# Four attention layers followed by a SiLU state scan and residual output

A Trainium2 kernel in raw Bass, and a series of changes to it. Each change is traced through the code, then its result is given.

The batch of 32 is handled in `GROUPS` = 8 passes of `G` = 4 sequences. While the main stream computes layer 0 for group g, the side stream computes layers 1 to 3 for group g - 1, and on each compute engine `interleave` merges the steps of the two streams. The tensor engine writes PSUM banks and increments `filled`; the Scalar or Vector engine evacuates them and increments `emptied`; Pool prepares residuals, masked queries and the reciprocal roots of the norms. Waits are cumulative: `i.at(each, n)` is g * each + n, so a semaphore needs exactly `each` increments per pass. After the passes, the tensor and Scalar engines alternate over 127 scan steps, and Vector copies nine groups of output rows from PSUM.

## The inputs

The reference program's inputs, by name, type and shape:

~~~text
x: float32 [32, 128, 128]
ctx_1024: float32 [32, 128, 128]
itok_BxS2_4_31999: int32 [32, 128]
ctxb_2048x64: float32 [32, 128, 64]
mask_BxS2_bf1: bool [32, 128]
mask_BxS_ik0: int32 [32, 128]
L0_xattn_sa_wq: float32 [128, 1024]
L0_xattn_sa_bq: float32 [1024]
L0_xattn_sa_wk: float32 [128, 1024]
L0_xattn_sa_bk: float32 [1024]
L0_xattn_sa_wv: float32 [128, 1024]
L0_xattn_sa_bv: float32 [1024]
L0_xattn_sa_wo: float32 [1024, 128]
L0_xattn_sa_bo: float32 [128]
L0_xattn_ca_wq: float32 [128, 1024]
L0_xattn_ca_bq: float32 [1024]
L0_xattn_ca_wk: float32 [128, 1024]
L0_xattn_ca_bk: float32 [1024]
L0_xattn_ca_wv: float32 [128, 1024]
L0_xattn_ca_bv: float32 [1024]
L0_xattn_ca_wo: float32 [1024, 128]
L0_xattn_ca_bo: float32 [128]
L0_xattn_ffn_w1: float32 [128, 512]
L0_xattn_ffn_b1: float32 [512]
L0_xattn_ffn_w2: float32 [512, 128]
L0_xattn_ffn_b2: float32 [128]
L0_xattn_ln1_g: float32 [128]
L0_xattn_ln1_b: float32 [128]
L0_xattn_ln2_g: float32 [128]
L0_xattn_ln2_b: float32 [128]
L0_xattn_ln3_g: float32 [128]
L0_xattn_ln3_b: float32 [128]
L1_xattn_Wq: float32 [128, 128]
L1_xattn_bq: float32 [128]
L1_xattn_Wk: float32 [128, 128]
L1_xattn_bk: float32 [128]
L1_xattn_Wv: float32 [128, 128]
L1_xattn_bv: float32 [128]
L2_xattn_e_wq: float32 [128, 128]
L2_xattn_e_wk: float32 [128, 128]
L2_xattn_e_wv: float32 [128, 128]
L2_xattn_e_wm: float32 [128, 128]
L2_xattn_e_w1: float32 [128, 256]
L2_xattn_e_w2: float32 [256, 128]
L2_xattn_e_g1: float32 [128]
L2_xattn_e_b1: float32 [128]
L2_xattn_e_g2: float32 [128]
L2_xattn_e_b2: float32 [128]
L2_xattn_d_wq0: float32 [128, 128]
L2_xattn_d_wk0: float32 [128, 128]
L2_xattn_d_wv0: float32 [128, 128]
L2_xattn_d_wm0: float32 [128, 128]
L2_xattn_d_wq1: float32 [128, 128]
L2_xattn_d_wk1: float32 [128, 128]
L2_xattn_d_wv1: float32 [128, 128]
L2_xattn_d_wm1: float32 [128, 128]
L2_xattn_d_w1: float32 [128, 256]
L2_xattn_d_w2: float32 [256, 128]
L2_xattn_d_g0: float32 [128]
L2_xattn_d_b0: float32 [128]
L2_xattn_d_g1: float32 [128]
L2_xattn_d_b1: float32 [128]
L2_xattn_d_g2: float32 [128]
L2_xattn_d_b2: float32 [128]
L3_xattn_A: float32 [64, 64]
L3_xattn_Bmat: float32 [128, 64]
L3_xattn_Cmat: float32 [64, 128]
L3_xattn_W_in: float32 [128, 128]
L3_xattn_b_in: float32 [128]
L3_xattn_W_qkv: float32 [384, 128]
L3_xattn_b_qkv: float32 [384]
L3_xattn_W_o: float32 [128, 128]
L3_xattn_b_o: float32 [128]
L3_xattn_W_prog: float32 [128, 64]
L3_xattn_b_prog: float32 [128]
L3_xattn_g1: float32 [128]
L3_xattn_beta1: float32 [128]
L3_xattn_g2: float32 [128]
L3_xattn_beta2: float32 [128]
~~~

## The kernel

This version passes the check below. Parts that the changes do not touch are left out, as marked.

~~~python
from contextlib import ExitStack
import numpy as np
import concourse.bass as bass
from concourse import mybir
F32 = mybir.dt.float32
BF16 = mybir.dt.bfloat16
I32 = mybir.dt.int32
U8 = mybir.dt.uint8
ALU = mybir.AluOpType
ACT = mybir.ActivationFunctionType
AX = mybir.AxisListType
B, T, E = 32, 128, 128
G = 4
GROUPS = B // G
GT = G * T
H0, D0 = 16, 64
C0 = H0 * D0 // 128
H1, D1 = 16, 8
H2, D2 = 8, 16
H3, D3 = 8, 16
FC0 = 4
FC2 = 2
NS = 64
NP = 64
BIG = 2.0 ** 100
SMALL = {"l1": (H1 // 4, D1 + 1), "l3": (H3 // 4, D3 + 1)}
SMALL_UNITS = G * (H1 + H3) // 4
UNITS = C0 * G // 2
# ... lines 29 to 55 left out
MAIN_STEPS = main_steps()
NO_FILL = ("scale", "norm")
IDLE = 1
SIDE_PACE = ([8] * (2 + IDLE) + [4] * (SMALL["l1"][0] * G + 2) + [3] * 37
             + [4] * (SMALL["l3"][0] * G + 2) + [4] * 7)
SIDE_STEPS = len(SIDE_PACE)
SETUP_STEPS = 9
# ... lines 63 to 102 left out
    def attention(tag):
        per = SMALL[tag][0]
        for u in range(per * G + 2):
            if u >= 2 and (u - 1) % per == 0:
                order.append(((tag, "o", (u - 2) // per), 7, "D"))
            if 1 <= u <= per * G:
                order.append(((tag, "t", u - 1), 6, "AD"[u % 2]))
            if u < per * G:
                order.append(((tag, "s", u), 5, "A"))
# ... lines 112 to 127 left out
MAIN, SIDE = Stream(main_fills()), Stream(side_fills())
MAIN_LN = ("ln1", "ln2", "ln3")
SIDE_LN = ("en", "enf", "d0", "d1", "d1f", "b3", "x3", "z3")
RESIDUALS = ("en", "enf", "d0", "d1", "d1f")
COLUMNS = ("L0_xattn_sa_bo", "L0_xattn_ca_bo", "L0_xattn_ffn_b2", "L0_xattn_sa_bq", "L0_xattn_sa_bk",
           "L0_xattn_ca_bq", "L0_xattn_ca_bk", "L0_xattn_ffn_b1")
VECTORS = ("L0_xattn_ln1_g", "L0_xattn_ln1_b", "L0_xattn_ln2_g", "L0_xattn_ln2_b", "L0_xattn_ln3_g",
# ... lines 135 to 138 left out
COLUMN_WIDTH = {n: {"bo": 1, "b2": 1, "b1": FC0}.get(n[-2:], C0) for n in COLUMNS}
COLUMN_WIDTH["L3_xattn_b_qkv"] = 3
COLUMN_WIDTH.update({n: 1 for n in VECTORS})
COLUMN_AT, NCOLS = {}, 0
# ... lines 143 to 145 left out
GB = {"ln1": ("L0_xattn_ln1_g", "L0_xattn_ln1_b"), "ln2": ("L0_xattn_ln2_g", "L0_xattn_ln2_b"),
# ... lines 147 to 151 left out
SQUARES = ("L2_xattn_e_wq", "L2_xattn_e_wk", "L2_xattn_e_wv", "L2_xattn_e_wm", "L2_xattn_d_wq0",
# ... lines 153 to 155 left out
TURNED = (("L1_xattn_Wq", 128, 128, 0), ("L1_xattn_Wk", 128, 128, 0), ("L1_xattn_Wv", 128, 128, 0),
# ... lines 157 to 159 left out
TURN = {(n, r0): k for k, (n, _, _, r0) in enumerate(TURNED)}
MAIN_VSTEPS = 43
SIDE_VSTEPS = 41
SETUP_FIRST = 8
SETUP_VSTEPS = 18
FINAL_STEPS = 4
FINAL_BLOCKS = T // FINAL_STEPS
FINAL_GROUPS = [(n, 4) for n in range(0, FINAL_BLOCKS - 4, 4)] + [(FINAL_BLOCKS - 4, 3), (FINAL_BLOCKS - 1, 1)]
class Pass:
    def __init__(self, g):
        self.g = g
    def at(self, each, n):
        return self.g * each + n
def interleave(main, side, pace=SIDE_PACE):
    taken, due = 0, 0
    for n, _ in enumerate(main):
        while side is not None and taken < len(pace) and due * len(MAIN_STEPS) < (n + 1) * sum(pace):
            next(side)
            due += pace[taken]
            taken += 1
    assert side is None or next(side, "end") == "end"
def alone(stream):
    return sum(1 for _ in stream)
def build_program(nc, I, out):
    with ExitStack() as ctx:
        def sb(name, shape, dt=F32):
            return ctx.enter_context(nc.sbuf_tensor(name, shape, dt))
        def sem(name):
            return ctx.enter_context(nc.semaphore(name))
        ps = ctx.enter_context(nc.psum_tensor("ps", [128, 8, 512], F32))
        ident = sb("ident", [128, 128])
        ident_h = sb("ident_h", [128, 128], BF16)
        causal = sb("causal", [128, 128], BF16)
        head16 = sb("head16", [128, 8])
        head8 = sb("head8", [128, 16])
        quad8 = sb("quad8", [128, 4])
        quad16 = sb("quad16", [128, 4])
        quad8_b = sb("quad8_b", [128, 4])
        quad16_b = sb("quad16_b", [128, 4])
        mean_col = sb("mean_col", [128, 1])
        minus_half = sb("minus_half", [128, G])
        w_qkv = {t: sb(f"w_qkv_{t}", [128, 3, H0 * D0]) for t in ("sa", "ca")}
        w_o = {t: sb(f"w_o_{t}", [128, C0, E]) for t in ("sa", "ca")}
        bv_all = {t: sb(f"bv_all_{t}", [128, H0 * D0]) for t in ("sa", "ca")}
        w_f1 = sb("w_f1", [128, FC0 * 128])
        w_f2 = sb("w_f2", [128, FC0, E])
        w_sq = sb("w_sq", [128, len(SQUARES), 128])
        w_l2f1 = {b: sb(f"w_l2f1_{b}", [128, FC2 * 128]) for b in ("en", "d1")}
        w_l2f2 = {b: sb(f"w_l2f2_{b}", [128, FC2, E]) for b in ("en", "d1")}
        turned = sb("turned", [128, len(TURNED), 128])
        w_b = sb("w_b", [128, 2 * NS])
# ... lines 211 to 298 left out
        max_ready = {MAIN: sem("max_ready_main"), SIDE: sem("max_ready_side")}
        scaled = sem("scaled")
        stats_ready = {MAIN: sem("stats_ready_main"), SIDE: sem("stats_ready_side")}
        rstd_ready = {MAIN: sem("rstd_ready_main"), SIDE: sem("rstd_ready_side")}
        queries_ready = sem("queries_ready")
        keys_ready = sem("keys_ready")
        neg_ready = sem("neg_ready")
        exp_ready = sem("exp_ready")
        residual_ready = sem("residual_ready")
        main_residual_ready = sem("main_residual_ready")
        scan_mm = sem("scan_mm")
        scan_silu = sem("scan_silu")
        fin_mm = sem("fin_mm")
        fin_copy = sem("fin_copy")
        stored = sem("stored")
        block = ctx.enter_context(nc.Block())
        def v1(name):
            return cols[name]
        def bank(st, name):
            return ps[:, st.bank[name], :]
        def wait_filled(eng, i, st, name):
            eng.wait_ge(filled[st], i.at(st.fills, st.fill[name]))
        def wait_emptied(eng, i, st, name):
            by = st.by[name]
            eng.wait_ge(emptied[st, by], i.at(st.total[by], st.rank[name]))
        def head_of(item, h):
            c, b0 = item[2] // 2, 2 * (item[2] % 2)
            part = slice(64 * h, 64 * h + 64)
            return (headsT[part, c, b0 * T:(b0 + 2) * T].rearrange("p (b q) -> p b q", b=2),
                    bank(MAIN, item)[part, :].rearrange("p (b h q) -> p b h q", b=2, h=2)[:, :, h, :])
        def wait_all_emptied(eng, i, st, names):
            last = {}
            for name in names:
                by = st.by[name]
                last[by] = max(last.get(by, 0), st.rank[name])
            for by, rank in last.items():
                eng.wait_ge(emptied[st, by], i.at(st.total[by], rank))
        def passes(eng, main, side, setup):
            interleave(main(Pass(0)), setup, [1] * SETUP_STEPS)
            for g in range(1, GROUPS):
                interleave(main(Pass(g)), side(Pass(g - 1)))
            assert alone(side(Pass(GROUPS - 1))) == SIDE_STEPS
# ... lines 341 to 343 left out
            def load(s, n, dst, src):
                sp.dma_start(dst, src).then_inc(s, 16)
                n[0] += 16
            def load_inputs(g):
                for dst, name in ((x_in, "x"), (c_in, "ctx_1024")):
                    sp.dma_start(dst[:, :, :], I[name][g * G:g * G + G, :, :].rearrange("g t e -> t g e")).then_inc(group_in, 16)
            def load_valid(g):
                m = I["mask_BxS2_bf1"].rearrange("b t -> (b t)")[g * GT:g * GT + GT].partition_broadcast(128)
                sp.dma_start(valid_in[:, :], m).then_inc(group_in, 16)
            def load_skip(g):
                m = I["mask_BxS_ik0"].rearrange("b t -> (b t)")[g * GT:g * GT + GT].partition_broadcast(128)
                sp.dma_start(skip_in[:, :], m).then_inc(skip_loaded, 16)
# ... lines 356 to 399 left out
        def _(pool):
            P = nc.gpsimd
            step = [0]
            def link(ins):
                step[0] += 1
                ins.then_inc(consts_ready, 1)
                pool.wait_ge(consts_ready, step[0])
            def select(m, op, fill, base, pattern, mult):
                link(P.affine_select(out=m, in_=m, compare_op=op, fill=fill, base=base, pattern=pattern,
                                     channel_multiplier=mult))
            def band(m, n, width):
                link(P.memset(m, 1.0))
                select(m, ALU.is_ge, 0.0, 0, [[-width, n]], 1)
                select(m, ALU.is_ge, 0.0, width - 1, [[width, n]], -1)
# ... lines 414 to 428 left out
            n_const[0] = step[0]
            def carry_wait(n):
                P.tensor_tensor(pool_scratch[:, n:n + 1], minus_half[:, 0:1], minus_half[:, 0:1], ALU.mult)
            def root(i, st, tag, slot):
                tags = MAIN_LN if st is MAIN else SIDE_LN
                pool.wait_ge(stats_ready[st], i.at(len(tags), tags.index(tag) + 1))
                P.tensor_tensor(rstd[:, slot, :], var_eps[:, slot, :], minus_half[:, :], ALU.pow).then_inc(rstd_ready[st], 1)
            def main(i):
                kept = {("in", 0): ("a", "sa_bo"), ("ln1", "n"): ("b", "ca_bo"), ("ln2", "n"): ("a", "ffn_b2")}
                for step in MAIN_STEPS:
                    for item in step:
                        if item[1] == "y":
                            root(i, MAIN, item[0], 0)
                        if item in kept:
                            x, bias = kept[item]
                            wait_emptied(pool, i, MAIN, item)
                            carry_wait(5 + [*kept].index(item))
                            P.tensor_scalar(main_residual[:, :], xT[x][:, :], v1("L0_xattn_" + bias), None,
                                            ALU.add).then_inc(main_residual_ready, 1)
                    yield
            def side(i):
                def keep_residual(k, src, b):
                    carry_wait(3 + k)
                    P.tensor_scalar(residual[:, :], src, v1(b), None, ALU.add).then_inc(residual_ready, 1)
                pool.wait_ge(handed, i.at(1, 1))
                yield
                carry_wait(2)
                P.tensor_scalar(c2T[:, :], c_side[:, :], 2.0, None, ALU.mult).then_inc(keys_ready, 1)
                wait_emptied(pool, i, SIDE, ("l1", "q"))
                P.tensor_tensor(x_bias[:, :].rearrange("p (g r) -> p g r", g=G),
                                x_side[:, :].rearrange("p (g r) -> p g r", g=G),
                                l1_bv[:, :].unsqueeze(1).broadcast_to([128, G, 128]), ALU.add)
                P.tensor_tensor(qT[:, :], neg_q, attend[:, :], ALU.mult).then_inc(queries_ready, 1)
                yield
                for _ in range(IDLE):
                    yield
                for _ in range(SMALL["l1"][0] * G + 2):
                    yield
                for blk in ("en", "d0", "d1"):
                    if blk == "en":
                        pool.wait_ge(keys_ready, i.at(1, 1))
                        wait_emptied(pool, i, SIDE, ("l1", "o", G - 1))
                        keep_residual(0, c2T[:, :], GB["en"][1])
                    elif blk == "d0":
                        wait_emptied(pool, i, SIDE, ("enf", "n"))
                        keep_residual(1, x1T[:, :], GB["d0"][1])
                    else:
                        wait_emptied(pool, i, SIDE, ("d0", "n"))
                        keep_residual(2, x_side[:, :], GB["d1"][1])
                    for _ in range(6):
                        yield
                    root(i, SIDE, blk, 1)
                    yield
                    yield
                    if blk != "d0":
                        src = encT if blk == "en" else x1T
                        wait_emptied(pool, i, SIDE, (blk, "n"))
                        keep_residual(3 + (blk == "d1"), src[:, :], GB[blk + "f"][1])
                        yield
                        root(i, SIDE, blk + "f", 1)
                        yield
                        yield
                        yield
                root(i, SIDE, "b3", 1)
                root(i, SIDE, "x3", 2)
                yield
                yield
                yield
                yield
                yield
                for _ in range(SMALL["l3"][0] * G + 2):
                    yield
                yield
                yield
                root(i, SIDE, "z3", 1)
                yield
                yield
                yield
                yield
                yield
            passes(pool, main, side, None)
        @block.tensor
        def _(pe):
            mm = nc.tensor.matmul
            pe.wait_ge(consts_ready, n_const[0])
            pe.wait_ge(loaded_first, n_first[0])
            nc.tensor.transpose(ps[:, 5, 0:NCOLS], col_rows[:, :], ident[0:NCOLS, 0:NCOLS]).then_inc(setup_filled, 1)
            def turn4(st, name, src):
                for b in range(G):
                    last = nc.tensor.transpose(bank(st, name)[:, b * 128:b * 128 + 128], src(b), ident[:, :])
                last.then_inc(filled[st], 1)
            def one(st, name, lhs, rhs):
                mm(bank(st, name)[0:lhs.shape[-1], :], lhs, rhs, start=True, stop=True).then_inc(filled[st], 1)
            def sums(st, tag, terms):
                for b in range(G):
                    dst = bank(st, (tag, "y"))[:, b * 128:b * 128 + 128]
                    todo = list(terms(b))
                    for n, (l, r) in enumerate(todo):
                        last = mm(dst, l, r, start=(n == 0), stop=(n == len(todo) - 1))
                last.then_inc(filled[st], 1)
            def norm_turn(i, st, tag, slot):
                wait_emptied(pe, i, st, (tag, "y"))
                turn4(st, (tag, "n"), lambda b: normed[slot][:, b, :])
            def token(x, b):
                return x[:, b * T:b * T + T]
            def before_filling(i, item, *needed):
                held = [MAIN.before[item]] if MAIN.before[item] is not None else []
                wait_all_emptied(pe, i, MAIN, held + list(needed))
            def project(i, item):
                tag, kind, n = item[:3]
                x = {"sa": xT["a"], "ca": xT["b"] if kind == "q" else cT}[tag]
                if item == ("ca", "v", 0, 0):
                    pe.wait_ge(loaded_ca, n_ca[0])
                needed = {("sa", "k", 0): [("in", 0), ("in", 1)], ("ca", "q", 0): [("ln1", "n")]}
                before_filling(i, item, *needed.get(item, []))
                if kind == "v":
                    one(MAIN, item, token(x, item[3]), w_qkv[tag][:, 2, n * 512:n * 512 + 512])
                else:
                    one(MAIN, item, w_qkv[tag][:, "qk".index(kind), n * 128:n * 128 + 128], x[:, :])
            def scores(i, item):
# ... lines 549 to 556 left out
                mm(bank(MAIN, item), ident_h[:, :], mask.unsqueeze(2).broadcast_to([128, 2, 2, T]),
                   start=False, stop=True, skip_group_check=True).then_inc(filled[MAIN], 1)
            def turn(i, item):
                tag, _, u = item
                before_filling(i, item)
                pe.wait_ge(scaled, i.at(2 * UNITS, u + 1 + (0 if tag == "sa" else UNITS)))
                for h in range(4):
                    last = nc.tensor.transpose(bank(MAIN, item)[:, h * 128:h * 128 + 128],
                                               probs[:, u % 3, h * 128:h * 128 + 128], ident[:, :])
                last.then_inc(filled[MAIN], 1)
            def outputs(i, item):
                tag, _, u = item
                c, b0 = u // 2, 2 * (u % 2)
                first_use = [(tag, "v", c // 4, b) for b in range(G)] if u % (UNITS // 2) == 0 else []
                before_filling(i, item, (tag, "t", u), *first_use)
                for n in range(2):
                    last = mm(bank(MAIN, item)[:, n * 256:n * 256 + 256],
                              values[:, c // 4, b0 + n, (c % 4) * 128:(c % 4) * 128 + 128],
                              probsT[:, u % 2, n * 256:n * 256 + 256], start=True, stop=True)
                last.then_inc(filled[MAIN], 1)
# ... lines 577 to 614 left out
            def attention_small(i, tag, value):
                per, d1 = SMALL[tag]
                features = 128 // per
                for s in range(per * G + 2):
                    if s >= 2:
                        u = s - 2
                        b, q = u // per, u % per
                        wait_emptied(pe, i, SIDE, (tag, "t", u))
                        if q == 0 and b:
                            wait_emptied(pe, i, SIDE, (tag, "o", b - 1))
                        for h in range(4):
                            at = (q * 4 + h) * d1
                            last = mm(bank(SIDE, (tag, "o", b))[:, at:at + d1], s_probsT[:, u % 2, h * 128:h * 128 + 128],
                                      value[:, b, q * 4 + h, :], start=True, stop=True)
                        if q == per - 1:
                            last.then_inc(filled[SIDE], 1)
                    if 1 <= s <= per * G:
                        u = s - 1
                        wait_emptied(pe, i, SIDE, (tag, "s", u))
                        if u:
                            wait_emptied(pe, i, SIDE, (tag, "t", u - 1))
                        for h in range(4):
                            last = nc.tensor.transpose(bank(SIDE, (tag, "t", u))[:, h * 128:h * 128 + 128],
                                                       s_probs[:, u % 2, h * 128:h * 128 + 128], ident[:, :])
                        last.then_inc(filled[SIDE], 1)
                    if s < per * G:
                        b, q = s // per, s % per
                        part = slice(features * q, features * q + features)
                        mm(bank(SIDE, (tag, "s", s)), qT[part, b * T:b * T + T],
                           kx[part, :, b * T:b * T + T], start=True, stop=True).then_inc(filled[SIDE], 1)
                    yield
                wait_emptied(pe, i, SIDE, (tag, "o", G - 1))
            def token_values(name, src, w):
                for b in range(G):
                    last = mm(bank(SIDE, name)[:, b * 128:b * 128 + 128], token(src, b), w, start=True, stop=True)
                last.then_inc(filled[SIDE], 1)
            def wT(n, r0=0):
                return turned[:, TURN[n, r0], :]
            def side(i):
                pe.wait_ge(handed, i.at(1, 1))
                one(SIDE, ("l1", "q"), wT("L1_xattn_Wq"), x_side[:, :])
                one(SIDE, ("l1", "k"), wT("L1_xattn_Wk"), c_side[:, :])
                token_values(("l1", "v"), c_side, wT("L1_xattn_Wv"))
                yield
                yield
                for _ in range(IDLE):
                    yield
                pe.wait_ge(queries_ready, i.at(1, 1))
                wait_emptied(pe, i, SIDE, ("l1", "k"))
                wait_emptied(pe, i, SIDE, ("l1", "v"))
                yield from attention_small(i, "l1", l1v)
                for blk, q_src, kv_src in (("en", c2T, c2T), ("d0", x1T, x1T), ("d1", x_side, encT)):
                    def w(k):
                        return w_sq[:, SQUARES.index(L2W[blk].format(k)), :]
                    if blk == "d1":
                        wait_emptied(pe, i, SIDE, ("d0", "n"))
                    one(SIDE, (blk, "q"), w("q"), q_src[:, :])
                    for k in "kv":
                        for b in range(G):
                            last = mm(bank(SIDE, (blk, k))[:, b * 128:b * 128 + 128], token(kv_src, b), w(k),
                                      start=True, stop=True)
                        last.then_inc(filled[SIDE], 1)
                    yield
# ... lines 678 to 719 left out
                turn4(SIDE, ("x3", "y"), lambda b: token(x_side, b))
                yield
                yield
                norm_turn(i, SIDE, "b3", 1)
                norm_turn(i, SIDE, "x3", 2)
                yield
                wait_emptied(pe, i, SIDE, ("x3", "n"))
                one(SIDE, ("l3", "q"), wT("L3_xattn_W_qkv"), l3x)
                one(SIDE, ("l3", "k"), wT("L3_xattn_W_qkv", 128), l3b)
                token_values(("l3", "v"), l3b, wT("L3_xattn_W_qkv", 256))
                yield
                yield
                wait_emptied(pe, i, SIDE, ("l3", "k"))
                wait_emptied(pe, i, SIDE, ("l3", "v"))
                wait_emptied(pe, i, SIDE, ("l3", "q"))
                yield from attention_small(i, "l3", l3v)
                turn4(SIDE, ("l3", "ot"), lambda b: token(tok, b))
                yield
                wait_emptied(pe, i, SIDE, ("l3", "ot"))
                one(SIDE, ("l3", "x"), wT("L3_xattn_W_o"), tokT[:, :])
                yield
                wait_emptied(pe, i, SIDE, ("l3", "x"))
                turn4(SIDE, ("z3", "y"), lambda b: token(x1T, b))
                yield
                yield
# ... lines 745 to 753 left out
            def setup_side():
# ... lines 755 to 768 left out
                mm(ps[:, 6, 0:B], turned[0:NP, TURN["L3_xattn_W_prog", 0], :], prog_mean, start=True, stop=True)
                mm(ps[:, 7, 0:1], wT("L3_xattn_W_o"), qkvb[:, 2:3], start=True, stop=True).then_inc(setup_filled, 1)
                yield
                pe.wait_ge(setup_emptied, 3)
# ... lines 773 to 775 left out
            def scan_step(k):
                if k > 1:
                    pe.wait_ge(scan_silu, k - 1)
                mm(ps[:, k % 2, 0:B], aT, scan_in[:, k - 1, :], start=True, stop=True).then_inc(scan_mm, 1)
            def final_rows(x, j):
                return x[:, j * FINAL_STEPS:(j + 1) * FINAL_STEPS, :].rearrange("p t b -> p (t b)")
            def final_bank(j):
                n = max(n for n, (first, _) in enumerate(FINAL_GROUPS) if first <= j)
                at = (j - FINAL_GROUPS[n][0]) * E
                return n, ps[:, 2 + n % 2, at:at + E]
            def final_states(j):
                n, dst = final_bank(j)
                if j == FINAL_GROUPS[n][0] and n >= 2:
                    pe.wait_ge(fin_copy, n - 1)
                mm(dst, final_rows(scan_in, j), w_c[:, :], start=True, stop=False)
            def final_residual(j):
                n, dst = final_bank(j)
                last = mm(dst, final_rows(x2_all, j), ident[:, :], start=False, stop=True, is_transpose=True)
                if j == sum(FINAL_GROUPS[n]) - 1:
                    last.then_inc(fin_mm, 1)
            def keep_busy(width):
                mm(ps[:, 5, 0:width], ident_h[:, :], mask_ca[:, :, :].rearrange("p g t -> p (g t)")[:, 0:width],
                   start=True, stop=True)
            for k in range(1, T):
                scan_step(k)
                if k >= FINAL_STEPS and k % FINAL_STEPS == 0:
                    final_states(k // FINAL_STEPS - 1)
                elif k >= FINAL_STEPS and k % FINAL_STEPS == 1:
                    final_residual(k // FINAL_STEPS - 1)
                    keep_busy(256)
                else:
                    keep_busy(512)
            pe.wait_ge(scan_silu, T - 1)
            final_states(FINAL_BLOCKS - 1)
            final_residual(FINAL_BLOCKS - 1)
        @block.scalar
        def _(act):
            A = nc.scalar.activation
            act.wait_ge(setup_step, SETUP_FIRST)
            def take(i, st, name, dst, fn, view=None, width=512, **kw):
                wait_filled(act, i, st, name)
                s = bank(st, name)[:, 0:width]
                A(dst, view(s) if view else s, fn, **kw).then_inc(emptied[st, "A"], 1)
            def exps(i, st, tag, before, u, src_max, dst, sums=None):
                act.wait_ge(max_ready[st], i.at(2 * UNITS if st is MAIN else SMALL_UNITS, before + u + 1))
                for h in range(4):
                    last = A(dst[:, u % dst.shape[1], h * 128:h * 128 + 128], bank(st, (tag, "s", u))[:, h * 128:h * 128 + 128],
                             ACT.Exp, bias=src_max[:, u % 2, h:h + 1], scale=1.0,
                             **({} if sums is None else {"accum_out": sums[:, u % 3, h:h + 1]}))
                last.then_inc(emptied[st, "A"], 1)
            def main(i):
                for step in MAIN_STEPS:
                    for item in step:
# ... lines 829 to 840 left out
                        elif kind == "k":
                            c = item[2]
                            wait_filled(act, i, MAIN, item)
                            for h in range(2):
                                rows_of = slice(64 * h, 64 * h + 64)
                                last = A(keys[rows_of, c % 2, h, :], bank(MAIN, item)[rows_of, :], ACT.Identity,
                                         bias=cols[f"L0_xattn_{tag}_bk"][rows_of, c:c + 1], scale=1.0)
                            last.then_inc(emptied[MAIN, "A"], 1)
                        elif kind == "s":
                            exps(i, MAIN, tag, 0 if tag == "sa" else UNITS, item[2], neg_max, probs, prob_sums)
                        elif kind == "o":
                            wait_filled(act, i, MAIN, item)
                            for h in range(2):
                                dst, src = head_of(item, h)
                                last = A(dst, src, ACT.Copy)
                            last.then_inc(emptied[MAIN, "A"], 1)
                        elif kind == "t":
                            take(i, MAIN, item, probsT[:, item[2] % 2, :], ACT.Copy)
                    yield
            def attention_small(i, tag, before):
                units = SMALL[tag][0] * G
                for s in range(units + 2):
                    if 1 <= s <= units and SIDE.by[tag, "t", s - 1] == "A":
                        take(i, SIDE, (tag, "t", s - 1), s_probsT[:, (s - 1) % 2, :], ACT.Copy)
                    if s < units:
                        exps(i, SIDE, tag, before, s, s_max, s_probs)
                    yield
            def spread(i, name, fn, quad, quad_b):
                wait_filled(act, i, SIDE, name)
                for j in range(4):
                    last = A(kx[:, j, :], bank(SIDE, name), fn, bias=quad_b[:, j:j + 1], scale=quad[:, j:j + 1])
                last.then_inc(emptied[SIDE, "A"], 1)
            def side(i):
                spread(i, ("l1", "k"), ACT.Relu, quad8, quad8_b)
                yield
                yield
                for _ in range(IDLE):
                    yield
                yield from attention_small(i, "l1", 0)
                for n, blk in enumerate(("en", "d0", "d1")):
                    for m in range(2):
                        act.wait_ge(neg_ready, i.at(6, 2 * n + m + 1))
                        A(expn[m], neg[m], ACT.Exp).then_inc(exp_ready, 1)
                    take(i, SIDE, (blk, "v"), l2v[:, :, 0:128], ACT.Copy,
                         view=lambda s: s.rearrange("p (g n) -> p g n", g=G))
                    for _ in range(4):
                        yield
                    take(i, SIDE, (blk, "ot"), tokT[:, :], ACT.Copy)
                    yield
                    yield
                    yield
                    yield
                    if blk != "d0":
                        for c in range(FC2):
                            take(i, SIDE, (blk, "f", c), l2h[:, c, :], ACT.Relu)
                        yield
                        yield
                        yield
                        yield
                yield
                yield
                yield
                spread(i, ("l3", "k"), ACT.Identity, quad16, quad16_b)
                take(i, SIDE, ("l3", "v"), l3v[:, :, :, 0:D3], ACT.Copy,
                     view=lambda s: s.rearrange("p (g h d) -> p g h d", g=G, h=H3))
                yield
                yield
                yield from attention_small(i, "l3", SMALL["l1"][0] * G)
                take(i, SIDE, ("l3", "ot"), tokT[:, :], ACT.Copy)
                yield
                yield
                yield
                yield
                yield
                take(i, SIDE, ("l3", "z"), zT, ACT.Identity, bias=v1("L3_xattn_b_in"), scale=1.0)
                yield
                yield
            passes(act, main, side, None)
            for k in range(1, T):
                act.wait_ge(scan_mm, k)
                A(states[:, k, :], ps[0:NS, k % 2, 0:B], ACT.Silu).then_inc(scan_silu, 1)
        @block.vector
        def _(dve):
            V = nc.vector
            count = {setup_step: 0, main_step: 0, side_step: 0}
            each = {setup_step: SETUP_VSTEPS, main_step: MAIN_VSTEPS, side_step: SIDE_VSTEPS}
            def link(i, s, ins):
                count[s] += 1
                ins.then_inc(s, 1)
                dve.wait_ge(s, i.at(each[s], count[s]))
# ... lines 931 to 942 left out
            def setup_side():
                for _ in range(SETUP_STEPS - 3):
                    yield
                dve.wait_ge(setup_filled, 2)
                for k, (n, r, c, r0) in enumerate(TURNED):
                    link(once, setup_step, V.tensor_copy(turned[0:c, k, 0:r],
                                                         ps[0:c, 5 + k // 4, (k % 4) * 128:(k % 4) * 128 + r]))
                V.memset(turned[:, TURN["L3_xattn_A", 0], NS:128], 0.0).then_inc(setup_emptied, 1)
                yield
                dve.wait_ge(setup_filled, 3)
                V.tensor_copy(prog_mean, ps[0:NP, 5, 0:B]).then_inc(setup_emptied, 1)
                yield
                dve.wait_ge(setup_filled, 4)
                V.tensor_scalar(mod[:, :], ps[:, 6, 0:B], v1("L3_xattn_b_prog"), None, ALU.add)
                V.tensor_scalar(l1_neg_bv[:, :], l1_bv[:, :], -1.0, None, ALU.mult)
                V.tensor_scalar(quad8_b[:, :], quad8[:, :], v1("L1_xattn_bk"), None, ALU.mult)
                V.tensor_scalar(quad16_b[:, :], quad16[:, :], qkvb[:, 1:2], None, ALU.mult)
                V.tensor_scalar(l3_bo[:, :], ps[:, 7, 0:1], v1("L3_xattn_b_o"), None, ALU.add).then_inc(setup_emptied, 1)
                yield
            def take(i, st, name, fn):
                wait_filled(dve, i, st, name)
                fn(bank(st, name)).then_inc(emptied[st, "D"], 1)
            def maxes(i, st, tag, u, dst):
                wait_filled(dve, i, st, (tag, "s", u))
                V.tensor_reduce(dst[:, u % 2, :], bank(st, (tag, "s", u)).rearrange(
                    "p (h k) -> p h k", h=4), AX.X, ALU.max, negate=True).then_inc(max_ready[st], 1)
            def moments(i, st, tag, slot, step):
                wait_filled(dve, i, st, (tag, "y"))
                for b in range(G):
                    last = V.bn_stats(stats[:, slot, b, :], bank(st, (tag, "y"))[:, b * 128:b * 128 + 128])
                link(i, step, last)
                V.memset(scratch[:, 0:1], 0.0)
                for b in range(G):
                    last = V.bn_aggr(meanvar[:, slot, b, :], stats[:, slot, b, :])
                link(i, step, last)
                V.tensor_scalar(var_eps[:, slot, :].unsqueeze(2), meanvar[:, slot, :, 1:2], 1e-12 if st is MAIN else 1e-5,
                                None, ALU.add).then_inc(stats_ready[st], 1)
            def normalise(i, st, tag, slot):
                tags = MAIN_LN if st is MAIN else SIDE_LN
                dve.wait_ge(rstd_ready[st], i.at(len(tags), tags.index(tag) + 1))
                for b in range(G):
                    last = V.tensor_scalar(normed[slot][:, b, :], bank(st, (tag, "y"))[:, b * 128:b * 128 + 128],
                                           meanvar[:, slot, b, 0:1], rstd[:, slot, b:b + 1], ALU.subtract, ALU.mult)
                last.then_inc(emptied[st, "D"], 1)
            def gain(i, st, tag, dst):
                g, b = (v1(n) for n in GB[tag])
                if tag in RESIDUALS:
                    dve.wait_ge(residual_ready, i.at(len(RESIDUALS), RESIDUALS.index(tag) + 1))
                    take(i, st, (tag, "n"), lambda s: V.scalar_tensor_tensor(
                        out=dst, in0=s, scalar=g, in1=residual[:, :], op0=ALU.mult, op1=ALU.add))
                else:
                    take(i, st, (tag, "n"), lambda s: V.tensor_scalar(dst, s, g, b, ALU.mult, ALU.add))
# ... lines 995 to 1018 left out
            def main(i):
                count[main_step] = 0
                make_masks(i)
                for step in MAIN_STEPS:
                    for item in step:
# ... lines 1024 to 1037 left out
                        elif kind == "k":
                            c = item[2]
                            wait_filled(dve, i, MAIN, item)
                            for h in range(2):
                                rows_of = slice(64 * h, 64 * h + 64)
                                last = V.tensor_scalar(keys[rows_of, c % 2, h, :], bank(MAIN, item)[rows_of, :],
                                                       cols[f"L0_xattn_{tag}_bk"][rows_of, c:c + 1], None, ALU.add)
                            last.then_inc(emptied[MAIN, "D"], 1)
                        elif kind == "v":
                            o, b = item[2:]
# ... lines 1048 to 1053 left out
                        elif kind == "o":
                            wait_filled(dve, i, MAIN, item)
                            for h in range(2):
                                dst, src = head_of(item, h)
                                last = V.tensor_copy(dst, src)
                            last.then_inc(emptied[MAIN, "D"], 1)
                        elif kind == "y":
                            moments(i, MAIN, tag, 0, main_step)
# ... lines 1062 to 1067 left out
            def hand_over(i):
                wait_emptied(dve, i, MAIN, ("ln3", "n"))
                V.tensor_scalar(x_side[:, :], xT["b"][:, :], 1.0, None, ALU.mult)
                V.tensor_scalar(c_side[:, :], cT[:, :], 1.0, None, ALU.mult)
                dve.wait_ge(skip_loaded, i.at(16, 16))
                V.tensor_scalar(attend[:, :], skip_in[:, :], 0.0, D1 ** -0.5, ALU.not_equal, ALU.mult).then_inc(handed, 1)
            def attention_small(i, tag):
                per, d1 = SMALL[tag]
                n, d = 4 * per, d1 - 1
                for s in range(per * G + 2):
                    if s >= 2 and (s - 1) % per == 0:
                        b = (s - 2) // per
                        wait_filled(dve, i, SIDE, (tag, "o", b))
                        o = bank(SIDE, (tag, "o", b))[:, 0:n * d1].rearrange("p (h d) -> p h d", d=d1)
                        link(i, side_step, V.reciprocal(s_inv[:, b % 2, 0:n].unsqueeze(2), o[:, :, d:d1]))
                        at = slice(b * T, b * T + T)
                        last = V.tensor_tensor(tok[:, at].rearrange("p (h d) -> p h d", d=d), o[:, :, 0:d],
                                               s_inv[:, b % 2, 0:n].unsqueeze(2).broadcast_to([128, n, d]), ALU.mult)
                        if tag == "l1":
                            link(i, side_step, last)
                            last = V.tensor_tensor(x1T[:, at], tok[:, at], x_bias[:, at], ALU.add)
                        last.then_inc(emptied[SIDE, "D"], 1)
                    if 1 <= s <= per * G and SIDE.by[tag, "t", s - 1] == "D":
                        take(i, SIDE, (tag, "t", s - 1), lambda x: V.tensor_copy(
                            s_probsT[:, (s - 1) % 2, :], x))
                    if s < per * G:
                        maxes(i, SIDE, tag, s, s_max)
                    yield
            def side(i):
                count[side_step] = 0
                wait_filled(dve, i, SIDE, ("l1", "q"))
                dve.wait_ge(handed, i.at(1, 1))
                V.tensor_scalar(neg_q, bank(SIDE, ("l1", "q")), v1("L1_xattn_bq"), 0.0, ALU.add, ALU.max).then_inc(emptied[SIDE, "D"], 1)
                take(i, SIDE, ("l1", "v"), lambda s: V.tensor_tensor(
                    l1v[:, :, :, 0:D1], s.rearrange("p (g h d) -> p g h d", g=G, h=H1),
# ... lines 1103 to 1108 left out
                for n, blk in enumerate(("en", "d0", "d1")):
                    both = (((blk, "q"), qT[:, :]), ((blk, "k"), l2k[:, :]))
                    for m, (name, _) in enumerate(both):
                        wait_filled(dve, i, SIDE, name)
                        V.tensor_scalar(neg[m], bank(SIDE, name), 0.0, None, ALU.min).then_inc(neg_ready, 1)
                    yield
                    for m, (name, dst) in enumerate(both):
                        dve.wait_ge(exp_ready, i.at(6, 2 * n + m + 1))
                        V.scalar_tensor_tensor(out=dst, in0=bank(SIDE, name), scalar=0.0, in1=expn[m],
                                               op0=ALU.max, op1=ALU.add).then_inc(emptied[SIDE, "D"], 1)
                    yield
                    for m in range(2):
# ... lines 1121 to 1127 left out
                        V.tensor_tensor(kvb[:, 2 * m:2 * m + 2, 128:136], s[:, :, 128:129].broadcast_to([128, 2, 8]),
                                        head16[:, :].unsqueeze(1).broadcast_to([128, 2, 8]), ALU.mult).then_inc(emptied[SIDE, "D"], 1)
                    yield
                    for m in range(2):
# ... lines 1132 to 1137 left out
                        V.tensor_tensor(tok[:, 2 * m * 128:2 * m * 128 + 256].rearrange("p (g h d) -> p g h d", g=2, d=D2),
                                        s[:, :, 0:128].rearrange("p g (h d) -> p g h d", d=D2),
                                        z.unsqueeze(3).broadcast_to([128, 2, H2, D2]), ALU.mult).then_inc(emptied[SIDE, "D"], 1)
                    yield
                    yield
# ... lines 1143 to 1180 left out
                def group(n):
                    return slice(i.g * n, i.g * n + n)
# ... lines 1183 to 1196 left out
            for n, (first, blocks) in enumerate(FINAL_GROUPS):
                dve.wait_ge(fin_mm, n + 1)
                V.tensor_copy(fin_rows[:, first // 4, (first % 4) * E:(first % 4 + blocks) * E],
                              ps[:, 2 + n % 2, 0:blocks * E]).then_inc(fin_copy, 1)
def kernel(**inputs):
    import concourse.bacc as _bacc
# ... lines 1203 to 1205 left out
    for name, a in inputs.items():
# ... lines 1207 to 1212 left out
        aps[name] = nc.dram_tensor(f"in_{name}", a.shape, mybir.dt.from_np(a.dtype), kind="ExternalInput").ap()
    out = nc.dram_tensor("out_0", (B, T, E), F32, kind="ExternalOutput").ap()
# ... lines 1215 to 1218 left out
~~~

## The check

Each version is built for the chip and then run in the instruction-level simulator with its race detector on. The run must end, and the outputs must be finite and agree with the reference within bounds. A version can fail by a data race (a PSUM bank conflict among them), a semaphore race, a deadlock, NaN or inf, wrong values, a read of memory that it has not written, or a refusal by the build. The simulator fills memory that was never written with NaN and refuses most reads of bytes that still belong to an earlier tile.

## Change 1, to the kernel above

~~~diff
--- before.py
+++ after.py
@@ -194,8 +194,6 @@
         head8 = sb("head8", [128, 16])
         quad8 = sb("quad8", [128, 4])
         quad16 = sb("quad16", [128, 4])
-        quad8_b = sb("quad8_b", [128, 4])
-        quad16_b = sb("quad16_b", [128, 4])
         mean_col = sb("mean_col", [128, 1])
         minus_half = sb("minus_half", [128, G])
         w_qkv = {t: sb(f"w_qkv_{t}", [128, 3, H0 * D0]) for t in ("sa", "ca")}
@@ -447,6 +445,12 @@
                                             ALU.add).then_inc(main_residual_ready, 1)
                     yield
             def side(i):
+                def spread(n, name, quad):
+                    wait_emptied(pool, i, SIDE, name)
+                    carry_wait(n)
+                    for j in range(4):
+                        last = P.tensor_scalar(kx[:, j, :], k0[:, :], quad[:, j:j + 1], None, ALU.mult)
+                    last.then_inc(keys_ready, 1)
                 def keep_residual(k, src, b):
                     carry_wait(3 + k)
                     P.tensor_scalar(residual[:, :], src, v1(b), None, ALU.add).then_inc(residual_ready, 1)
@@ -459,6 +463,7 @@
                                 x_side[:, :].rearrange("p (g r) -> p g r", g=G),
                                 l1_bv[:, :].unsqueeze(1).broadcast_to([128, G, 128]), ALU.add)
                 P.tensor_tensor(qT[:, :], neg_q, attend[:, :], ALU.mult).then_inc(queries_ready, 1)
+                spread(0, ("l1", "k"), quad8)
                 yield
                 for _ in range(IDLE):
                     yield
@@ -466,7 +471,7 @@
                     yield
                 for blk in ("en", "d0", "d1"):
                     if blk == "en":
-                        pool.wait_ge(keys_ready, i.at(1, 1))
+                        pool.wait_ge(keys_ready, i.at(3, 1))
                         wait_emptied(pool, i, SIDE, ("l1", "o", G - 1))
                         keep_residual(0, c2T[:, :], GB["en"][1])
                     elif blk == "d0":
@@ -495,6 +500,7 @@
                 yield
                 yield
                 yield
+                spread(1, ("l3", "k"), quad16)
                 yield
                 for _ in range(SMALL["l3"][0] * G + 2):
                     yield
@@ -660,7 +666,7 @@
                 for _ in range(IDLE):
                     yield
                 pe.wait_ge(queries_ready, i.at(1, 1))
-                wait_emptied(pe, i, SIDE, ("l1", "k"))
+                pe.wait_ge(keys_ready, i.at(3, 2))
                 wait_emptied(pe, i, SIDE, ("l1", "v"))
                 yield from attention_small(i, "l1", l1v)
                 for blk, q_src, kv_src in (("en", c2T, c2T), ("d0", x1T, x1T), ("d1", x_side, encT)):
@@ -802,9 +808,6 @@
                     final_states(k // FINAL_STEPS - 1)
                 elif k >= FINAL_STEPS and k % FINAL_STEPS == 1:
                     final_residual(k // FINAL_STEPS - 1)
-                    keep_busy(256)
-                else:
-                    keep_busy(512)
             pe.wait_ge(scan_silu, T - 1)
             final_states(FINAL_BLOCKS - 1)
             final_residual(FINAL_BLOCKS - 1)
@@ -865,13 +868,8 @@
                     if s < units:
                         exps(i, SIDE, tag, before, s, s_max, s_probs)
                     yield
-            def spread(i, name, fn, quad, quad_b):
-                wait_filled(act, i, SIDE, name)
-                for j in range(4):
-                    last = A(kx[:, j, :], bank(SIDE, name), fn, bias=quad_b[:, j:j + 1], scale=quad[:, j:j + 1])
-                last.then_inc(emptied[SIDE, "A"], 1)
             def side(i):
-                spread(i, ("l1", "k"), ACT.Relu, quad8, quad8_b)
+                take(i, SIDE, ("l1", "k"), k0[:, :], ACT.Relu, bias=v1("L1_xattn_bk"), scale=1.0)
                 yield
                 yield
                 for _ in range(IDLE):
@@ -900,7 +898,7 @@
                 yield
                 yield
                 yield
-                spread(i, ("l3", "k"), ACT.Identity, quad16, quad16_b)
+                take(i, SIDE, ("l3", "k"), k0[:, :], ACT.Identity, bias=qkvb[:, 1:2], scale=1.0)
                 take(i, SIDE, ("l3", "v"), l3v[:, :, :, 0:D3], ACT.Copy,
                      view=lambda s: s.rearrange("p (g h d) -> p g h d", g=G, h=H3))
                 yield
@@ -955,8 +953,6 @@
                 dve.wait_ge(setup_filled, 4)
                 V.tensor_scalar(mod[:, :], ps[:, 6, 0:B], v1("L3_xattn_b_prog"), None, ALU.add)
                 V.tensor_scalar(l1_neg_bv[:, :], l1_bv[:, :], -1.0, None, ALU.mult)
-                V.tensor_scalar(quad8_b[:, :], quad8[:, :], v1("L1_xattn_bk"), None, ALU.mult)
-                V.tensor_scalar(quad16_b[:, :], quad16[:, :], qkvb[:, 1:2], None, ALU.mult)
                 V.tensor_scalar(l3_bo[:, :], ps[:, 7, 0:1], v1("L3_xattn_b_o"), None, ALU.add).then_inc(setup_emptied, 1)
                 yield
             def take(i, st, name, fn):
~~~

The key spreading moves to a Pool `spread` from `k0` into `kx`, counted on `keys_ready`; the bias products and the `keep_busy` calls are removed. Two things are to be checked: whether the tensor engine's waits before `attention_small` for `"l3"` cover Pool's second `spread` into `kx`, and whether the `keys_ready` thresholds match three increments per pass.

Pool's `spread(1, ("l3", "k"), quad16)` passes `wait_emptied(pool, i, SIDE, name)`, then issues four writes of `kx[:, j, :]`, the last incrementing `keys_ready`. The `emptied` increment it waits for comes from the Scalar engine's `take` of `("l3", "k")`, which writes `k0`. Before layer 3 the tensor engine keeps `wait_emptied(pe, i, SIDE, ("l3", "k"))` and the like for `"v"` and `"q"`; these count Scalar or Vector evacuations, never a Pool write. One Scalar increment thus lets Pool start on `kx[:, 0, :]` and satisfies the tensor engine's key wait. The first layer-3 score matmul, with `features` = 64, reads partitions 0 to 63 of `kx` for all four j. No line orders that read after Pool's writes.

Pool increments `keys_ready` after `c2T`, after `spread(0, ...)` and after `spread(1, ...)`, three per pass. Pool's `i.at(3, 1)` is 3g + 1 and the tensor engine's `i.at(3, 2)` is 3g + 2, so both thresholds match. Increment 3g + 3, the one for layer 3's keys, is not awaited before the read. The access to `kx` is a data race.

Verdict: it fails with a data race.

Result: the version failed with a data race.

~~~text
RaceCondition: Single-core race (core 0)
READ(kx) without proper synchronization with prior op WRITE(kx) which is Pool instruction #66, but this READ is only synchronized with Pool instructions through #64.
Prior Instruction I-340 :  PL TensorScalarPtr out=[dt.float32@kx_set:[[2048, 128], [1, 512]]] in=[dt.float32@s_probsT_set:[[1024, 128], [1, 512]], dt.float32@quad16_set:[[4, 128], [1, 1]]] op0=AluOpType.mult reverse0=False op1=AluOpType.bypass reverse1=False apply_transpose=False is_tensor_scalar_addr=False is_scalar_tensor_tensor=False is_tensor_tensor_scan=False negate_second_output=False 
[cut]
~~~

## Change 2, to the kernel above

~~~diff
--- before.py
+++ after.py
@@ -194,8 +194,6 @@
         head8 = sb("head8", [128, 16])
         quad8 = sb("quad8", [128, 4])
         quad16 = sb("quad16", [128, 4])
-        quad8_b = sb("quad8_b", [128, 4])
-        quad16_b = sb("quad16_b", [128, 4])
         mean_col = sb("mean_col", [128, 1])
         minus_half = sb("minus_half", [128, G])
         w_qkv = {t: sb(f"w_qkv_{t}", [128, 3, H0 * D0]) for t in ("sa", "ca")}
@@ -447,6 +445,12 @@
                                             ALU.add).then_inc(main_residual_ready, 1)
                     yield
             def side(i):
+                def spread(n, name, quad):
+                    wait_emptied(pool, i, SIDE, name)
+                    carry_wait(n)
+                    for j in range(4):
+                        last = P.tensor_scalar(kx[:, j, :], k0[:, :], quad[:, j:j + 1], None, ALU.mult)
+                    last.then_inc(keys_ready, 1)
                 def keep_residual(k, src, b):
                     carry_wait(3 + k)
                     P.tensor_scalar(residual[:, :], src, v1(b), None, ALU.add).then_inc(residual_ready, 1)
@@ -459,6 +463,7 @@
                                 x_side[:, :].rearrange("p (g r) -> p g r", g=G),
                                 l1_bv[:, :].unsqueeze(1).broadcast_to([128, G, 128]), ALU.add)
                 P.tensor_tensor(qT[:, :], neg_q, attend[:, :], ALU.mult).then_inc(queries_ready, 1)
+                spread(0, ("l1", "k"), quad8)
                 yield
                 for _ in range(IDLE):
                     yield
@@ -466,7 +471,7 @@
                     yield
                 for blk in ("en", "d0", "d1"):
                     if blk == "en":
-                        pool.wait_ge(keys_ready, i.at(1, 1))
+                        pool.wait_ge(keys_ready, i.at(3, 1))
                         wait_emptied(pool, i, SIDE, ("l1", "o", G - 1))
                         keep_residual(0, c2T[:, :], GB["en"][1])
                     elif blk == "d0":
@@ -495,6 +500,7 @@
                 yield
                 yield
                 yield
+                spread(1, ("l3", "k"), quad16)
                 yield
                 for _ in range(SMALL["l3"][0] * G + 2):
                     yield
@@ -660,7 +666,7 @@
                 for _ in range(IDLE):
                     yield
                 pe.wait_ge(queries_ready, i.at(1, 1))
-                wait_emptied(pe, i, SIDE, ("l1", "k"))
+                pe.wait_ge(keys_ready, i.at(3, 2))
                 wait_emptied(pe, i, SIDE, ("l1", "v"))
                 yield from attention_small(i, "l1", l1v)
                 for blk, q_src, kv_src in (("en", c2T, c2T), ("d0", x1T, x1T), ("d1", x_side, encT)):
@@ -729,7 +735,7 @@
                 token_values(("l3", "v"), l3b, wT("L3_xattn_W_qkv", 256))
                 yield
                 yield
-                wait_emptied(pe, i, SIDE, ("l3", "k"))
+                pe.wait_ge(keys_ready, i.at(3, 3))
                 wait_emptied(pe, i, SIDE, ("l3", "v"))
                 wait_emptied(pe, i, SIDE, ("l3", "q"))
                 yield from attention_small(i, "l3", l3v)
@@ -793,18 +799,12 @@
                 last = mm(dst, final_rows(x2_all, j), ident[:, :], start=False, stop=True, is_transpose=True)
                 if j == sum(FINAL_GROUPS[n]) - 1:
                     last.then_inc(fin_mm, 1)
-            def keep_busy(width):
-                mm(ps[:, 5, 0:width], ident_h[:, :], mask_ca[:, :, :].rearrange("p g t -> p (g t)")[:, 0:width],
-                   start=True, stop=True)
             for k in range(1, T):
                 scan_step(k)
                 if k >= FINAL_STEPS and k % FINAL_STEPS == 0:
                     final_states(k // FINAL_STEPS - 1)
                 elif k >= FINAL_STEPS and k % FINAL_STEPS == 1:
                     final_residual(k // FINAL_STEPS - 1)
-                    keep_busy(256)
-                else:
-                    keep_busy(512)
             pe.wait_ge(scan_silu, T - 1)
             final_states(FINAL_BLOCKS - 1)
             final_residual(FINAL_BLOCKS - 1)
@@ -865,13 +865,8 @@
                     if s < units:
                         exps(i, SIDE, tag, before, s, s_max, s_probs)
                     yield
-            def spread(i, name, fn, quad, quad_b):
-                wait_filled(act, i, SIDE, name)
-                for j in range(4):
-                    last = A(kx[:, j, :], bank(SIDE, name), fn, bias=quad_b[:, j:j + 1], scale=quad[:, j:j + 1])
-                last.then_inc(emptied[SIDE, "A"], 1)
             def side(i):
-                spread(i, ("l1", "k"), ACT.Relu, quad8, quad8_b)
+                take(i, SIDE, ("l1", "k"), k0[:, :], ACT.Relu, bias=v1("L1_xattn_bk"), scale=1.0)
                 yield
                 yield
                 for _ in range(IDLE):
@@ -900,7 +895,7 @@
                 yield
                 yield
                 yield
-                spread(i, ("l3", "k"), ACT.Identity, quad16, quad16_b)
+                take(i, SIDE, ("l3", "k"), k0[:, :], ACT.Identity, bias=qkvb[:, 1:2], scale=1.0)
                 take(i, SIDE, ("l3", "v"), l3v[:, :, :, 0:D3], ACT.Copy,
                      view=lambda s: s.rearrange("p (g h d) -> p g h d", g=G, h=H3))
                 yield
@@ -955,8 +950,6 @@
                 dve.wait_ge(setup_filled, 4)
                 V.tensor_scalar(mod[:, :], ps[:, 6, 0:B], v1("L3_xattn_b_prog"), None, ALU.add)
                 V.tensor_scalar(l1_neg_bv[:, :], l1_bv[:, :], -1.0, None, ALU.mult)
-                V.tensor_scalar(quad8_b[:, :], quad8[:, :], v1("L1_xattn_bk"), None, ALU.mult)
-                V.tensor_scalar(quad16_b[:, :], quad16[:, :], qkvb[:, 1:2], None, ALU.mult)
                 V.tensor_scalar(l3_bo[:, :], ps[:, 7, 0:1], v1("L3_xattn_b_o"), None, ALU.add).then_inc(setup_emptied, 1)
                 yield
             def take(i, st, name, fn):
~~~

The key spreading moves to a Pool `spread` from `k0` into `kx`, with tensor-engine waits on `keys_ready` for both layers; the bias products and `keep_busy` are removed. Two things are to be checked: whether each `keys_ready` threshold matches its increment among three per pass, and whether every overwrite of `k0` and `kx` is ordered after the last read of their previous contents.

Pool increments `keys_ready` after `c2T`, after `spread(0, ...)` and after `spread(1, ...)`. The waits ask 3g + 1 before `keep_residual(0, ...)`, 3g + 2 before layer 1 and 3g + 3 before layer 3. The Trainium skill (TensorE page) calls GPSIMD strict FIFO per core, and its GPSIMD page completes an instruction only when all eight cores are done. The increments therefore arrive in order, and each of the two from `spread` covers its four `kx` writes. For layer 3, the Scalar `take` stands two yields before `attention_small`, Pool's `spread` one, the tensor engine's wait none. Each threshold has its increment.

Pool reads `k0` before 3g + 2; only past that wait does the tensor engine fill `("l3", "k")`, which the Scalar `take` awaits before rewriting `k0`. Likewise 3g + 3 precedes the next pass's `("l1", "k")` fill. Before writing `kx`, Pool waits for that Scalar `take`, hence for a fill issued after the previous layer's score matmuls. The TensorE page has matmuls complete in program order, so those reads of `kx` are finished. In the printed lines, both buffers are ordered.

Verdict: it passes the check.

Result: the version passed the check.

## Change 3, to the kernel above

~~~diff
--- before.py
+++ after.py
@@ -802,9 +802,6 @@
                     final_states(k // FINAL_STEPS - 1)
                 elif k >= FINAL_STEPS and k % FINAL_STEPS == 1:
                     final_residual(k // FINAL_STEPS - 1)
-                    keep_busy(256)
-                else:
-                    keep_busy(512)
             pe.wait_ge(scan_silu, T - 1)
             final_states(FINAL_BLOCKS - 1)
             final_residual(FINAL_BLOCKS - 1)
~~~

Both calls of `keep_busy` are removed from the tensor engine's final scan loop, while its definition stays. Two things are to be checked: whether the waits on `scan_silu` and `fin_copy` alone order the remaining matmuls against the readers of their banks, and whether no later instruction depends on what `keep_busy` wrote to bank 5 of `ps`.

`scan_step(k)`, k = 1 to 127, writes bank k % 2 after waiting for `scan_silu` to reach k - 1. From k = 3 that count includes Scalar's read of step k - 2, the previous user of the bank. `FINAL_GROUPS` has nine groups: seven of 4 blocks, one of 3, one of 1. Group n uses bank 2 + n % 2, and from n = 2 its first block waits for `fin_copy` to reach n - 1, which includes copy n - 2 from that bank. The remaining `if` and `elif` still issue blocks 0 to 30 at k = 4 to 125, and block 31 follows the loop. `fin_mm` gets nine increments for Vector's nine waits. The ordering stands without the deleted calls.

`keep_busy` wrote `ps[:, 5, 0:width]` with `start=True, stop=True` and no `.then_inc`, so no semaphore loses a count. In the scan, Scalar reads banks 0 and 1, and Vector copies from banks 2 and 3. The Trainium skill (PSUM page) confines a starting matmul's clearing of written-bits to its own bank, so the groups in banks 2 and 3 accumulate unchanged. No printed line of the scan takes data from bank 5.

Verdict: it passes the check.

Result: the version passed the check.
